# A change to a kernel

A Trainium2 kernel in raw Bass. Each change is traced through the code before it is run; then its result is given, and at the end why.

## The inputs

The reference program's inputs, by name, type and shape:

~~~text
x: float32 [16, 256, 512]
ctx_1024: float32 [16, 256, 256]
mask_BxS2_bf1: bool [16, 256]
L0_xattn_Wq: float32 [512, 2048]
L0_xattn_Wk: float32 [256, 1024]
L0_xattn_Wv: float32 [256, 1024]
L0_xattn_Wo: float32 [2048, 512]
L0_ffn_gate_w: float32 [32, 512]
L0_ffn_gate_bias: float32 [32]
L0_ffn_w1: float32 [32, 512, 256]
L0_ffn_w2: float32 [32, 256, 512]
L0_ffn_w3: float32 [32, 512, 256]
L0_ffn_shared_gate: float32 [512, 512]
L0_ffn_shared_up: float32 [512, 512]
L0_ffn_shared_down: float32 [512, 512]
~~~

## The kernel

This version passes the check below. Parts that the changes do not touch are left out, as marked.

~~~python
from contextlib import ExitStack
from itertools import groupby
import numpy as np
import concourse.bass as bass
import concourse.mybir as mybir
F32, F16, U32, U8 = mybir.dt.float32, mybir.dt.float16, mybir.dt.uint32, mybir.dt.uint8
ALU = mybir.AluOpType
ACT = mybir.ActivationFunctionType
AX = mybir.AxisListType
P = 128
B, T, D = 16, 256, 512
S, DC = 256, 256
HEADS, KV, HD = 16, 8, 128
PAIR = HEADS // KV
E, TOPK, GROUPS, TOPG = 32, 4, 4, 2
F, FS = 256, 512
ROUTE_SCALE = 2.0
# ... lines 18 to 20 left out
TB, SB, KD, KC, FB, FSB = T // P, S // P, D // P, DC // P, F // P, FS // P
# ... lines 22 to 24 left out
W_S = 64.0
X_S = 64.0
# ... lines 27 to 30 left out
HE_S = 16.0
MASKED = 1e30
LN_EPS = 1e-5
SCORE_SCALE = 1.0 / float(np.sqrt(np.float32(HD)))
GLU = 1.0 / (W_S * X_S)
EY_S = HE_S * W_S / ROUTE_SCALE
PAIR_S = 16.0
EW = KD * 2 * F + FB * D
# ... lines 39 to 49 left out
EARLY = 24
RAMP = 18
NOT_BY_POOL = (10, 11, 14, 15, 16)
BESIDE = {}
for _e in range(E):
    if _e % 8 != 7 and EARLY + len(BESIDE) < len(PIECES):
        BESIDE[_e] = EARLY + len(BESIDE)
assert EARLY + len(BESIDE) == len(PIECES)
class Split:
    def __init__(self, hi, lo):
        self.hi, self.lo = hi, lo
    def __getitem__(self, at):
        return Split(self.hi[at], self.lo[at])
# ... lines 63 to 70 left out
def build(nc, x, ctx_t, mask, mask_cols, wq, wk, wv, wo, gate_t, gate_bias, w1, w2, w3,
          shared_gate, shared_up, shared_down, out):
    stack = ExitStack()
    with stack:
# ... lines 75 to 85 left out
        xn2_rows = nc.dram_tensor("xn2_rows", (N + CAP, 2 * D), F16, kind="Internal").ap()
        x2t_kept = nc.dram_tensor("x2t_kept", (3, P, 2 * KD * T), F16, kind="Internal").ap()
        slot_table = nc.dram_tensor("slot_table", (CAP * E, 2), U32, kind="Internal").ap()
        sizes = [(KC, KV * HD), (KC, KV * HD), (KD, HEADS * HD), (HEADS, D), (SB, KV * HD), (SB, KV * HD),
# ... lines 90 to 104 left out
        sd_s = split("sd_s", [FSB, D])
        gate_s = split("gate_s", [KD, E])
        weight_in = [sbuf(f"weight_in{n}", [2048]) for n in range(2)]
        x_in = [sbuf(f"x_in{n}", [TB, D]) for n in range(2)]
        xn_half = sbuf("xn_half", [TB, 2, D], F16)
# ... lines 110 to 135 left out
        x1 = sbuf("x1", [TB, D])
        xn2_half = sbuf("xn2_half", [TB, 2, D], F16)
# ... lines 138 to 167 left out
        earlier = sbuf("earlier", [P], F16)
# ... lines 169 to 183 left out
        rows_both = [both[:, :, :, :].rearrange("p h k t -> p (h k t)")[:, 0:2 * D].rearrange(
# ... lines 185 to 191 left out
        expert_h_t = [Split(*(half[:, n * FB * P:(n + 1) * FB * P].rearrange("p (f c) -> p f c", f=FB)
                              for half in (q_t.hi, q_t.lo))) for n in range(2)]
        expert_y = [x1[:, t, :] for t in range(TB)] + [
            xn2_half[:, t, :, :].rearrange("p h d -> p (h d)").bitcast(F32) for t in range(TB)] + [
            both[:, :, :, :].rearrange("p h k t -> p (h k t)")[:, 2 * D:4 * D].bitcast(F32) for both in xn_both]
# ... lines 197 to 201 left out
            return x2t_place[LATE.index(z)] if z in LATE[:4] else xn2_both[:, :, :, :]
        def late_x2t(n):
            return Split(x2t_place[n % 4][:, 0], x2t_place[n % 4][:, 1])
        late_hidden = [hidden, mask_add[0]]
        late_h_t = [h_t, Split(*(both[:, :, :, :].rearrange("p h k s -> p (h k s)").rearrange("p (f t) -> p f t", f=FSB)
                                 for both in ctx_both))]
        pair_match = [one_hot[:, :, :, :].rearrange("p t k e -> p (t k e)").bitcast(F16)[:, n * P:(n + 1) * P]
                      for n in range(2)]
        pair_y = o_t
        scratch = picked[:, :, :, :].rearrange("p t k e -> p (t k e)")
        row_f, to_spare, hits = scratch[:, 0:E], scratch[:, E:2 * E], scratch[:, 2 * E:2 * E + 1]
        second_rows = scratch[:, 3 * E:3 * E + E // 2].bitcast(U32)
        shared_y = [[weight_in[0][:, (2 * n + t) * D:(2 * n + t + 1) * D] for t in range(TB)] for n in range(2)]
        ps_score = [bank("ps_score0"), bank("ps_score1")]
        ps_fill = [bank("ps_fill0"), bank("ps_fill1")]
        ps_head = bank("ps_head")
        ps_query = bank("ps_query")
# ... lines 219 to 225 stand in the diff
        in_ctx, in_mask, in_const, out_blank = (signal(n) for n in ("in_ctx", "in_mask", "in_const", "out_blank"))
        in_weight = [signal(f"in_weight{n}") for n in range(4)]
        xt_turned, x2t_turned, out_rows, out_xn2, in_table = (signal(n) for n in ("xt_turned", "x2t_turned", "out_rows", "out_xn2", "in_table"))
        turned = [signal(f"turned{n}") for n in range(PAIR)]
        scattered = [signal(f"scattered{n}") for n in range(2)]
        gathered = [signal(f"gathered{n}") for n in range(4)]
        in_expert = [signal(f"in_expert{n}") for n in range(AHEAD)]
        out_x2t = signal("out_x2t")
        in_x2t = [signal(f"in_x2t{n}") for n in range(3)]
        added_first, added = signal("added_first"), signal("added")
        pe_key, pe_query, pe_value, pe_score, pe_head, pe_out = (
            signal(n) for n in ("pe_key", "pe_query", "pe_value", "pe_score", "pe_head", "pe_out"))
        pe_x2t, pe_gate, pe_rank, pe_up, pe_down = (
            signal(n) for n in ("pe_x2t", "pe_gate", "pe_rank", "pe_up", "pe_down"))
        pe_rows, pe_eup, pe_eht, pe_ey = (signal(n) for n in ("pe_rows", "pe_eup", "pe_eht", "pe_ey"))
        weight_hi, xn_hi, key_hi, query_hi, value_hi, head_hi, xn2_hi, ctx_hi, norm_hi = (
            signal(n) for n in ("weight_hi", "xn_hi", "key_hi", "query_hi", "value_hi", "head_hi", "xn2_hi", "ctx_hi",
# ... lines 243 to 258 left out
        table_scaled, etanhed, ehid, scaled_y = (signal(n) for n in ("table_scaled", "etanhed", "ehid", "scaled_y"))
        dve_own, pool_own = signal("dve_own"), signal("pool_own")
        matched, pe_merged, pair_hi, pair_lo = (signal(n) for n in ("matched", "pe_merged", "pair_hi", "pair_lo"))
# ... lines 262 to 270 left out
        jobs = [by_columns("wk", wk_s, wk, KC, 0, 512, 0), by_columns("wq", wq_s, wq, KD, 0, 256, 1),
                by_columns("wv", wv_s, wv, KC, 0, 512, 2), by_columns("wq", wq_s, wq, KD, 1, 256, 3),
                by_columns("wq", wq_s, wq, KD, 2, 256, 0), by_rows("wo", wo_s, wo, PAIR, D, 0, 1),
                by_columns("wv", wv_s, wv, KC, 1, 512, 2), by_columns("wq", wq_s, wq, KD, 3, 256, 3),
                by_rows("wo", wo_s, wo, PAIR, D, 1, 0), by_columns("wk", wk_s, wk, KC, 1, 512, 1)]
        for c in range(2, KV):
            if c + 2 < KV:
                jobs.append(by_columns("wq", wq_s, wq, KD, c + 2, 256, len(jobs) % 4))
            jobs.append(by_rows("wo", wo_s, wo, PAIR, D, c, len(jobs) % 4))
# ... lines 280 to 282 left out
        jobs += [by_rows("sd", sd_s, shared_down, 2, D, n, (2, 3)[n]) for n in range(2)]
# ... lines 284 to 313 left out
        before = {}
        for bank_no, first_use in ((0, [("value", 0, 0, 1)]), (1, [("key", 0), ("value", 0, 0, 0)])):
            held = list(first_use)
            for i in range(TURNS):
                b, j = divmod(i, KV)
                filler = (second, first)[bank_no](b, j)
                if filler:
                    held.append(filler)
                if bank_no == 1 and i + 1 < TURNS:
                    held.append(("key", i + 1))
# ... lines 324 to 338 left out
        def ups(n, f):
            return FSB * (DEFER + n) + f
        def downs(n, t):
            return TB * (DEFER + n) + t
        def piece_emptied(k):
            kind, n, at = PIECES[k]
            return (hid, ups(n, at) + 1) if kind == "u" else (staged, TB * n + at + 1)
        additions = [("s", n) for n in range(1, 3)]
        add_in = {e + e % 2: (n - 1, n) for n in (4, 6) for e, k in BESIDE.items() if PIECES[k] == ("d", n, TB - 1)}
# ... lines 348 to 359 left out
        def scaled_at(e):
            return e if e % 2 else e + 2
        def sync_program(sp):
# ... lines 363 to 385 left out
            def load_mask(b):
                if b:
                    sp.wait_ge(masked, b)
                sp.dma_start(mask_in[:, :], mask[b:b + 1, :].broadcast_to([P, S])).then_inc(in_mask, 16)
# ... lines 390 to 406 left out
            def turn_xn2(z, t):
# ... lines 408 to 410 left out
                elif z:
# ... lines 412 to 421 left out
            def load_x2t(n):
                sp.wait_ge(out_x2t, 48)
                sp.wait_ge(pe_up, ups(n - 4, FSB))
# ... lines 425 to 458 left out
            sp.dma_start(bias_row[:, :], gate_bias.broadcast_to([P, E])).then_inc(in_const, 16)
# ... lines 460 to 505 left out
        def pool_program(pool):
# ... lines 507 to 558 left out
            def ctx_high(b):
# ... lines 560 to 562 left out
                pool.tensor_scalar(ctx_s[b % 2].hi, ctx_in[:, :, :], C_S, 1.0, ALU.mult, ALU.mult).then_inc(ctx_hi, 1)
# ... lines 564 to 583 left out
            def hidden_split(z, f):
# ... lines 585 to 587 left out
                pool.tensor_scalar(h_t.hi[:, f, :], hidden[:, :], 1.0, 1.0, ALU.mult, ALU.mult).then_inc(glu_hi, 1)
                pool.wait_ge(glu_hi, FSB * z + f + 1)
                pool.tensor_tensor(h_t.lo[:, f, :], hidden[:, :], h_t.hi[:, f, :], ALU.subtract).then_inc(glu_lo, 1)
            def late_split(k):
# ... lines 592 to 594 left out
                u, both, src = ups(n, f), late_h_t[n % 2], late_hidden[f % 2]
# ... lines 596 to 601 left out
                pool.tensor_scalar(both.hi[:, f, :], src[:, :], 1.0, 1.0, ALU.mult, ALU.mult).then_inc(glu_hi, 1)
                pool.wait_ge(glu_hi, u + 1)
                pool.tensor_tensor(both.lo[:, f, :], src[:, :], both.hi[:, f, :], ALU.subtract).then_inc(glu_lo, 1)
# ... lines 605 to 636 left out
            def add_rows(e):
                pool.wait_ge(scaled_y, scaled_at(e))
                pool.wait_ge(added, adds_before["x", e])
                if e % 2:
                    pool.wait_ge(matched, e // 2 + 1)
                rows = second_rows[:, e // 2:e // 2 + 1] if e % 2 else table[:, e, 0:1]
                pool.indirect_dma_start(
                    out, bass.IndirectOffsetOnAxis(ap=rows, axis=0), expert_y[e % 6], None,
# ... lines 645 to 719 left out
        def act_program(act):
            def weight_high(n):
                act.wait_ge(in_weight[jobs[n][5]], 16 * (same_buffer(n).index(n) + 1))
                act.activation(jobs[n][1].hi, weight_buf(n), ACT.Copy, scale=W_S).then_inc(weight_hi, 1)
            def key_high(i):
# ... lines 725 to 727 left out
                act.activation(k_t.hi, ps_fill[1][:, 0:S], ACT.Copy, scale=1.0 / (W_S * C_S)).then_inc(key_hi, 1)
            def query_high(i):
# ... lines 730 to 732 left out
                act.activation(q_t.hi, ps_query[:, :], ACT.Copy, scale=1.0 / (W_S * X_S)).then_inc(query_hi, 1)
            def value_high(ps, b, half, s):
# ... lines 735 to 738 left out
                act.activation(v_s[b % 2].hi[:, s, half * 512:(half + 1) * 512], ps[:, :], ACT.Copy,
                               scale=value_scale[:, n:n + 1]).then_inc(value_hi, 1)
            def xn_high(b, t):
# ... lines 742 to 744 left out
                act.activation(xn_half[:, t, 0, :], xn_full(b)[:, t, :], ACT.Copy, scale=X_S).then_inc(xn_hi, 1)
            def xn2_high(z, t):
# ... lines 747 to 752 left out
                act.activation(xn2_half[:, t, 0, :], xn2_full[:, t, :], ACT.Copy, scale=X_S).then_inc(xn2_hi, 1)
            def last_copy(t):
                act.wait_ge(pe_x2t, t + 1)
                act.activation(x2t_both(B - 1)[:, :, :, t * P:(t + 1) * P], ps_last[t].rearrange(
                    "p (h k c) -> p h k c", h=2, k=KD), ACT.Copy, scale=1.0).then_inc(last_copied, 1)
            def store_last():
                z = B - 1
                act.dma_start(xn2_rows[z * T:(z + 1) * T, :].rearrange("(t p) d -> p t d", p=P),
                              xn2_half[:, :, :, :].rearrange("p t h d -> p t (h d)")).then_inc(out_xn2, 16)
                for t in range(TB):
                    r = z * T + t * P
                    act.dma_start(out[r:r + P, :], x1[:, t, :]).then_inc(out_rows, 16)
            def piece_high(k):
                kind, n, at = PIECES[k]
                if kind == "d":
                    return
                u, both = ups(n, at), late_h_t[n % 2]
                act.wait_ge(hid, u + 1)
                act.wait_ge(glu_lo, u)
                act.wait_ge(pe_down, downs(n - 1, 0))
# ... lines 773 to 779 stand in the diff
                    act.wait_ge(hid, u)
                    act.activation(tanh_g[:, :], ps[:, 0:T], ACT.Tanh, scale=0.5 * GLU).then_inc(tanhed, 1)
                    if k in NOT_BY_POOL:
                        piece_high(k)
                else:
                    act.wait_ge(pe_down, downs(n, at) + 1)
                    if n == 2:
                        act.wait_ge(added_first, 16 * TB)
                    elif n > 2:
                        act.wait_ge(added, adds_done["s", n - 2])
                    act.activation(shared_y[n % 2][at], ps[:, :], ACT.Copy, scale=1.0 / (HS_S * W_S)).then_inc(staged, 1)
            def gate_exp_neg(ps, z):
                act.wait_ge(pe_gate, z + 1)
                act.activation(exp_neg[:, :, :], ps[:, 0:TB * E].rearrange("p (t e) -> p t e", e=E), ACT.Exp,
                               scale=-1.0 / (W_S * X_S)).then_inc(gate_exp, 1)
            def shared_tanh(ps, z, f):
# ... lines 796 to 798 left out
                act.activation(tanh_g[:, :], ps[:, 0:T], ACT.Tanh, scale=0.5 * GLU).then_inc(tanhed, 1)
            def filler(use, ps):
# ... lines 801 to 805 left out
                elif kind == "gate":
                    gate_exp_neg(ps, *at)
                elif kind == "up":
                    shared_tanh(ps, *at)
            def exps(i):
                for c in range(CELLS):
                    act.wait_ge(maxed, CELLS * i + c + 1)
                    act.activation(probs[:, c, :], probs[:, c, :], ACT.Exp, bias=neg_max[:, c:c + 1], scale=-1.0,
                                   accum_out=prob_sum[:, c:c + 1]).then_inc(exped, 1)
            def scale_last(i):
                act.wait_ge(prob_scaled, i + 1)
                c = CELLS - 1
                act.activation(probs[:, c, :], probs[:, c, :], ACT.Copy, scale=prob_scale[:, c:c + 1]).then_inc(
                    last_scaled, 1)
            def head_high(i):
# ... lines 821 to 823 left out
                act.activation(o_t.hi, ps_head[:, :], ACT.Copy, scale=1.0 / P_S).then_inc(head_hi, 1)
            def expert_high(e, part):
# ... lines 826 to 831 left out
                elif part == 2 and e >= HELD:
                    act.wait_ge(pe_ey, e - HELD + 1)
                at = slice(part * THIRD, (part + 1) * THIRD)
                act.activation(expert_w[e % HELD].hi[:, at], expert_in[e % AHEAD][:, at], ACT.Copy, scale=W_S).then_inc(
                    expert_hi[part], 1)
            def copy_rows(e):
                act.wait_ge(pe_rows, e + 1)
                if e >= 2:
                    act.wait_ge(pe_eup, e - 1)
                act.activation(rows_both[e % 2], ps_rows.rearrange("p (h k c) -> p h k c", h=2, k=KD), ACT.Copy,
                               scale=1.0).then_inc(rows_copied, 1)
            def expert_tanh(e):
                act.wait_ge(pe_eup, e + 1)
                if e:
                    act.wait_ge(ehid, e)
                act.activation(expert_tanh_g, ps_score[e % 2][:, 0:F], ACT.Tanh, scale=0.5 * GLU).then_inc(etanhed, 1)
            def expert_ht_high(e):
                act.wait_ge(pe_eht, e + 1)
                if e >= 2:
                    act.wait_ge(pe_ey, e - 1)
                act.activation(expert_h_t[e % 2].hi, ps_head[:, 0:FB * P].rearrange("p (f c) -> p f c", f=FB), ACT.Copy,
# ... lines 853 to 859 stand in the diff
                    act.wait_ge(added, adds_done["x", e - 6])
# ... lines 861 to 871 stand in the diff
                xn_high(0, t)
            for n in (0, 1):
                weight_high(n)
            key_high(0)
            weight_high(2)
            query_high(0)
            weight_high(3)
            act.wait_ge(value_scaled, 1)
            for i in range(TURNS + 1):
                b, j = divmod(i, KV)
                if i == 0:
                    for n in split_amid[0]:
                        weight_high(n)
                if i < TURNS:
                    exps(i)
                if i == 0:
                    value_high(ps_fill[1], 0, 0, 0)
                if i < TURNS:
                    filler(first(b, j), ps_fill[1])
# ... lines 891 to 896 left out
                if i == 0:
                    value_high(ps_fill[0], 0, 0, 1)
# ... lines 899 to 903 left out
                if i < TURNS:
                    filler(second(b, j), ps_fill[0])
# ... lines 906 to 918 left out
                xn2_high(z, t)
            piece(4)
            expert_high(0, 1)
            piece(5)
            for t in range(TB):
                last_copy(t)
            store_last()
            piece(6)
            gate_exp_neg(ps_fill[1], z)
            piece(7)
            expert_high(0, 2)
            for k, e, part in ((8, 1, 0), (9, 1, 1), (10, 1, 2), (11, 2, 0), (12, 2, 1), (13, 2, 2)):
                piece(k)
                expert_high(e, part)
            for k in range(14, EARLY - 1):
                piece(k)
# ... lines 935 to 941 stand in the diff
                    expert_high(e + HELD, 0)
# ... lines 943 to 949 stand in the diff
                    piece_high(BESIDE[e])
                if e + HELD < E:
# ... lines 952 to 961 stand in the diff
                dve.wait_ge(weight_hi, n + 1)
                dve.scalar_tensor_tensor(jobs[n][1].lo, weight_buf(n), W_S, jobs[n][1].hi, ALU.mult,
                                         ALU.subtract).then_inc(weight_lo, 1)
            def bn_rows(which, src, t):
                dve.bn_stats(stats[which][:, t, :], src[:, t, :]).then_inc(*own.up())
            def bn_sums(which, stats_done):
                dve.wait_ge(*own.now())
                for t in range(TB):
                    m = dve.bn_aggr(mean_var[which][:, t, :], stats[which][:, t, :])
                m.then_inc(stats_done, 1)
            def x_stats_row(b, t):
                if b == 0:
                    dve.wait_ge(in_x[0] if t else in_first, 16)
                elif t == 0:
                    dve.wait_ge(in_x[b % 2], 16 * (b // 2 + 1))
                    dve.wait_ge(x_rstd, b)
# ... lines 978 to 985 left out
            def residual(z, t):
# ... lines 987 to 989 left out
                dve.scalar_tensor_tensor(x1[:, t, :], ps_out[t][:, :], 1.0 / (V_S * W_S), x_in[z % 2][:, t, :], ALU.mult,
# ... lines 991 to 1003 left out
            def ctx_low(b):
                dve.wait_ge(ctx_hi, b + 1)
                dve.scalar_tensor_tensor(ctx_s[b % 2].lo, ctx_in[:, :, :], C_S, ctx_s[b % 2].hi, ALU.mult,
                                         ALU.subtract).then_inc(ctx_lo, 1)
            def key_low(i):
                dve.wait_ge(key_hi, i + 1)
                dve.scalar_tensor_tensor(k_t.lo, ps_fill[1][:, 0:S], 1.0 / (W_S * C_S), k_t.hi, ALU.mult,
                                         ALU.subtract).then_inc(key_lo, 1)
            def query_low(i):
                dve.wait_ge(query_hi, i + 1)
                dve.scalar_tensor_tensor(q_t.lo, ps_query[:, :], 1.0 / (W_S * X_S), q_t.hi, ALU.mult,
                                         ALU.subtract).then_inc(query_lo, 1)
            def value_low(ps, b, half, s):
                dve.wait_ge(value_hi, 4 * b + 2 * half + s + 1)
                n, cols = b * SB + s, slice(half * 512, (half + 1) * 512)
                dve.scalar_tensor_tensor(v_s[b % 2].lo[:, s, cols], ps[:, :], value_scale[:, n:n + 1],
                                         v_s[b % 2].hi[:, s, cols], ALU.mult, ALU.subtract).then_inc(value_lo, 1)
            def xn_rest(b, t):
                dve.wait_ge(xn_hi, TB * b + t + 1)
                dve.scalar_tensor_tensor(xn_half[:, t, 1, :], xn_full(b)[:, t, :], X_S, xn_half[:, t, 0, :], ALU.mult,
                                         ALU.subtract).then_inc(xn_lo, 1)
            def xn2_rest(z, t):
                dve.wait_ge(xn2_hi, TB * z + t + 1)
                dve.scalar_tensor_tensor(xn2_half[:, t, 1, :], xn2_full[:, t, :], X_S, xn2_half[:, t, 0, :], ALU.mult,
                                         ALU.subtract).then_inc(xn2_lo, 1)
            def shared_glu(ps, z, f):
                dve.wait_ge(tanhed, FSB * z + f + 1)
                dve.scalar_tensor_tensor(gated[:, :], tanh_g[:, :], 1.0, ps[:, 0:T], ALU.add, ALU.mult).then_inc(*own.up())
                dve.wait_ge(*own.now())
                if z or f:
                    dve.wait_ge(glu_lo, FSB * z + f)
                dve.scalar_tensor_tensor(hidden[:, :], gated[:, :], 0.5 * GLU * GLU * HS_S, ps[:, T:2 * T], ALU.mult,
                                         ALU.mult).then_inc(hid, 1)
            def piece(k):
# ... lines 1038 to 1044 stand in the diff
                dve.wait_ge(glu_lo, u - 1 if k else u)
                dve.scalar_tensor_tensor(late_hidden[f % 2][:, :], gated[:, :], 0.5 * GLU * GLU * HS_S, ps[:, T:2 * T],
                                         ALU.mult, ALU.mult).then_inc(hid, 1)
            def piece_rest(k):
                kind, n, f = PIECES[k]
                if kind == "d":
                    return
                both = late_h_t[n % 2]
                dve.wait_ge(glu_hi, ups(n, f) + 1)
                dve.scalar_tensor_tensor(both.lo[:, f, :], late_hidden[f % 2][:, :], 1.0, both.hi[:, f, :], ALU.mult,
                                         ALU.subtract).then_inc(glu_lo, 1)
            def add_shared(ps, z, t):
                dve.wait_ge(pe_down, TB * z + t + 1)
                dve.scalar_tensor_tensor(x1[:, t, :], ps[:, :], 1.0 / (HS_S * W_S), x1[:, t, :], ALU.mult,
                                         ALU.add).then_inc(shared_done, 1)
            def place(ps, z):
                dve.wait_ge(pe_rank, z + 1)
                dve.wait_ge(*own.now())
                dve.tensor_tensor(position[:, :, :], ps[:, 0:TB * E].rearrange("p (t e) -> p t e", e=E),
                                  taken[:, :].unsqueeze(1).broadcast_to([P, TB, E]), ALU.add).then_inc(*own.up())
                dve.wait_ge(*own.now())
                dve.tensor_tensor(taken[:, :], ps[:, TB * E:(TB + 1) * E], taken[:, :], ALU.add).then_inc(placed, 1)
            def filler(use, ps):
# ... lines 1068 to 1072 left out
                elif kind == "up":
                    shared_glu(ps, *at)
                elif kind == "rank":
                    place(ps, *at)
                elif kind == "down":
                    add_shared(ps, *at)
            def maxima(i):
# ... lines 1080 to 1085 left out
                for c in range(CELLS):
# ... lines 1087 to 1089 left out
                    dve.tensor_tensor_reduce(
                        out=probs[:, c, :], in0=ps_score[h][:, t * S:(t + 1) * S], in1=mask_add[b % 2][:, :],
                        scale=-SCORE_SCALE, scalar=3e38, op0=ALU.add, op1=ALU.min,
# ... lines 1093 to 1104 left out
            def head_low(i):
                dve.wait_ge(head_hi, i + 1)
                dve.scalar_tensor_tensor(o_t.lo, ps_head[:, :], 1.0 / P_S, o_t.hi, ALU.mult, ALU.subtract).then_inc(
# ... lines 1108 to 1110 left out
            def choose_0(z):
# ... lines 1112 to 1116 left out
                dve.tensor_tensor(biased[:, :, :], score[:, :, :], bias_row[:, :].unsqueeze(1).broadcast_to([P, TB, E]),
# ... lines 1118 to 1127 left out
            def choose_3():
                mine = group_score[:, :, :].unsqueeze(3).broadcast_to(full)
                other = group_score[:, :, :].unsqueeze(2).broadcast_to(full)
# ... lines 1131 to 1134 left out
                dve.tensor_tensor(ties[:, :, :, :], ties[:, :, :, :], lower[:, :, :].unsqueeze(1).broadcast_to(full),
# ... lines 1136 to 1144 left out
            def choose_5():
                dve.wait_ge(*own.now())
                dve.tensor_tensor(by_group, by_group, group_rank[:, :, :].rearrange("p t g -> p (t g)").unsqueeze(2)
                                  .broadcast_to([P, TB * GROUPS, EPG]), ALU.mult).then_inc(*own.up())
# ... lines 1149 to 1155 left out
            def choose_7():
# ... lines 1157 to 1159 left out
                for t in range(TB):
                    dve.tensor_tensor(one_hot[:, t, :, :], expert_no[:, :].unsqueeze(1).broadcast_to([P, TOPK, E]),
                                      chosen[:, t, :].unsqueeze(2).broadcast_to([P, TOPK, E]), ALU.is_equal).then_inc(
# ... lines 1163 to 1170 left out
            def pick(values):
                for t in range(TB):
                    dve.tensor_tensor(picked[:, t, :, :], one_hot[:, t, :, :],
                                      values[:, t, :].unsqueeze(1).broadcast_to([P, TOPK, E]), ALU.mult).then_inc(*own.up())
# ... lines 1175 to 1186 left out
            def choose_11(z):
# ... lines 1188 to 1190 left out
                dve.tensor_tensor(entry[z % 2][:, :, :, 1].bitcast(F32), weight[:, :, :],
                                  weight_inv[:, :].unsqueeze(2).broadcast_to([P, TB, TOPK]), ALU.mult).then_inc(weighed, 1)
# ... lines 1193 to 1200 left out
            def expert_low(e, part):
                dve.wait_ge(expert_hi[part], e + 1)
                at = slice(part * THIRD, (part + 1) * THIRD)
                dve.scalar_tensor_tensor(expert_w[e % HELD].lo[:, at], expert_in[e % AHEAD][:, at], W_S,
                                         expert_w[e % HELD].hi[:, at], ALU.mult, ALU.subtract).then_inc(
                    expert_lo[part], 1)
            def expert_glu(e):
                ps = ps_score[e % 2]
                dve.wait_ge(etanhed, e + 1)
                dve.scalar_tensor_tensor(expert_gated, expert_tanh_g, 1.0, ps[:, 0:F], ALU.add, ALU.mult).then_inc(
                    *own.up())
                dve.wait_ge(*own.now())
                if e:
                    dve.wait_ge(pe_eht, e)
                dve.scalar_tensor_tensor(expert_h, expert_gated, slot_weight[:, e:e + 1], ps[:, F:2 * F], ALU.mult,
                                         ALU.mult).then_inc(ehid, 1)
            def expert_ht_low(e):
                dve.wait_ge(eht_hi, e + 1)
                dve.scalar_tensor_tensor(expert_h_t[e % 2].lo, ps_head[:, 0:FB * P].rearrange("p (f c) -> p f c", f=FB),
# ... lines 1220 to 1226 stand in the diff
                dve.tensor_scalar(pair_match[m % 2], ps_head[:, FB * P:(FB + 1) * P], row_f[:, e + 1:e + 2], EY_S / PAIR_S,
                                  ALU.is_equal, ALU.mult).then_inc(*own.up())
                dve.wait_ge(*own.now())
                dve.reduce_sum(hits, pair_match[m % 2], AX.X).then_inc(*own.up())
                dve.wait_ge(*own.now())
                dve.scalar_tensor_tensor(second_rows[:, m:m + 1], hits, to_spare[:, e + 1:e + 2], row_f[:, e + 1:e + 2],
# ... lines 1233 to 1239 stand in the diff
                x_stats_row(0, t)
            x_norm(0)
            for t in range(TB):
                xn_rest(0, t)
            ctx_low(0)
            for n in (0, 1):
                weight_low(n)
            key_low(0)
            dve.wait_ge(in_const, 32)
            dve.tensor_scalar(value_scale[:, :], mask_cols_in[:, :], V_S / (W_S * C_S), None, ALU.mult).then_inc(
                value_scaled, 1)
            dve.wait_ge(value_scaled, 1)
            weight_low(2)
            query_low(0)
            weight_low(3)
            for i in range(TURNS + 1):
                b, j = divmod(i, KV)
# ... lines 1257 to 1287 left out
                if live:
                    prob_scales(i)
                    filler(first(b, j), ps_fill[1])
                else:
                    piece(1)
                if i == 0:
                    value_low(ps_fill[1], 0, 0, 0)
# ... lines 1295 to 1308 left out
                if live:
                    filler(second(b, j), ps_fill[0])
                if i + 1 < TURNS and not early_key:
                    key_low(i + 1)
                if i == 0:
                    value_low(ps_fill[0], 0, 0, 1)
# ... lines 1315 to 1363 left out
            place(ps_fill[1], z)
# ... lines 1365 to 1367 left out
            piece_rest(10)
            for k, e, part in ((11, 0, 2), (14, 1, 0), (15, 1, 1), (16, 1, 2)):
# ... lines 1370 to 1372 left out
                piece_rest(k)
# ... lines 1374 to 1380 left out
            dve.tensor_scalar(slot_weight[:, :], table[:, :, 1].bitcast(F32), 0.5 * GLU * GLU * HE_S / ROUTE_SCALE,
                              None, ALU.mult).then_inc(table_scaled, 1)
            dve.tensor_copy(row_f, table[:, :, 0]).then_inc(table_scaled, 1)
            dve.wait_ge(table_scaled, 2)
            dve.tensor_scalar(to_spare, row_f, spare_row[:, 0:1], -PAIR_S / EY_S, ALU.subtract, ALU.mult).then_inc(
                table_scaled, 1)
            for k in (21, 22, 23):
                piece(k)
            for e in range(E + 1):
                if e < E:
                    expert_glu(e)
                if e >= 1 and e - 1 + HELD < E:
                    expert_low(e - 1 + HELD, 1)
                if e in BESIDE:
                    piece(BESIDE[e])
                if e + HELD < E:
# ... lines 1397 to 1408 stand in the diff
            def products(dst, pairs, start=True, stop=True):
                for n, (a, b) in enumerate(pairs):
                    pe.matmul(dst, a.hi, b.hi, start=start and n == 0, stop=False)
                    pe.matmul(dst, a.hi, b.lo, start=False, stop=False)
                    m = pe.matmul(dst, a.lo, b.hi, start=False, stop=stop and n == len(pairs) - 1)
                return m
            def transposes(ps, src, done):
                for k, columns in enumerate(src):
                    m = pe.transpose(ps[:, k * P:(k + 1) * P], columns, ident[:, :])
                m.then_inc(done, 1)
            def query(i, h):
                b, g = divmod(i, KV)
                if h == 0:
                    pe.wait_ge(xt_turned, 16 * TB * (b + 1))
                    pe.wait_ge(weight_lo, prepared["wq", g])
                    if i:
                        pe.wait_ge(query_lo, i)
                n = (g * PAIR + h) * HD
                m = products(ps_query[:, h * T:(h + 1) * T],
# ... lines 1428 to 1430 left out
            def key(i):
# ... lines 1432 to 1436 left out
                products(ps_fill[1][:, 0:S], [(wk_s[:, k, g * HD:(g + 1) * HD], ctx_s[b % 2][:, k, :])
                                              for k in range(KC)]).then_inc(pe_key, 1)
            def value(ps, b, half, s):
                pe.wait_ge(ctx_lo, b + 1)
                pe.wait_ge(weight_lo, prepared["wv", half])
                products(ps[:, :], [(ctx_s[b % 2][:, k, s * P:(s + 1) * P], wv_s[:, k, half * 512:(half + 1) * 512])
# ... lines 1443 to 1454 left out
            def gate(ps, z):
# ... lines 1456 to 1458 left out
                for t in range(TB):
                    m = products(ps[:, t * E:(t + 1) * E],
# ... lines 1461 to 1465 left out
                    for u in range(t + 1):
                        pe.matmul(ps[:, t * E:(t + 1) * E], (earlier if u == t else ones)[:, :], uses[:, u, :],
                                  start=u == 0, stop=u == t)
                for u in range(TB):
                    m = pe.matmul(ps[:, TB * E:(TB + 1) * E], ones[:, :], uses[:, u, :], start=u == 0, stop=u == TB - 1)
                m.then_inc(pe_rank, 1)
            def up(ps, z, f):
                x2t_ready(z)
                pe.wait_ge(weight_lo, prepared["su", 1])
                for n, w in enumerate((sg_s, su_s)):
                    m = products(ps[:, n * T:(n + 1) * T],
                                 [(w[:, k, f * P:(f + 1) * P], xn2_t[:, k, :]) for k in range(KD)])
                m.then_inc(pe_up, 1)
            def down(ps, z, t):
                pe.wait_ge(glu_lo, FSB * (z + 1))
                pe.wait_ge(weight_lo, prepared["sd", 1])
# ... lines 1482 to 1489 stand in the diff
                else:
                    pe.wait_ge(*emptied(before["end", 0]))
                if kind == "u":
                    if n >= 4:
                        pe.wait_ge(in_x2t[n - 4], 16)
                    else:
                        x2t_ready(LATE[n])
                    for m_, w in enumerate((sg_s, su_s)):
                        m = products(ps[:, m_ * T:(m_ + 1) * T],
                                     [(w[:, k_, at * P:(at + 1) * P], late_x2t(n)[:, k_, :]) for k_ in range(KD)])
                    m.then_inc(pe_up, 1)
                else:
                    pe.wait_ge(glu_lo, ups(n, FSB))
                    products(ps[:, :], [(late_h_t[n % 2][:, f, at * P:(at + 1) * P], sd_s[:, f, :])
                                        for f in range(FSB)]).then_inc(pe_down, 1)
            def filler(use, ps):
# ... lines 1506 to 1512 left out
                elif kind == "gate":
                    gate(ps, *at)
                elif kind == "rank":
                    rank(ps, *at)
                elif kind == "up":
                    up(ps, *at)
                elif kind == "down":
                    down(ps, *at)
            def scores(i):
# ... lines 1522 to 1525 left out
                for h in range(PAIR):
                    for t in range(TB):
                        c = h * T + t * P
                        m = products(ps_score[h][:, t * S:(t + 1) * S], [(q_t[:, c:c + P], k_t)])
                    m.then_inc(pe_score, 1)
            def attend(i):
# ... lines 1532 to 1535 left out
                for h in range(PAIR):
                    pe.wait_ge(turned[h], 16 * (i + 1))
                    cells = slice(h * TB, (h + 1) * TB)
                    m = products(ps_head[:, h * T:(h + 1) * T].rearrange("p (c t) -> p c t", c=TB),
                                 [(v_s[b % 2][:, s, g * HD:(g + 1) * HD], p_t[s][:, cells, :]) for s in range(SB)])
                m.then_inc(pe_head, 1)
            def project(i):
# ... lines 1543 to 1547 left out
                for t in range(TB):
                    m = products(ps_out[t][:, :], [(o_t[:, h * T + t * P:h * T + (t + 1) * P], wo_s[:, g * PAIR + h, :])
                                                   for h in range(PAIR)], start=g == 0, stop=g == KV - 1)
                m.then_inc(pe_out, 1)
            def expert_rows(e):
                pe.wait_ge(gathered[e % 4], 16 * (e // 4 + 1))
                if e:
                    pe.wait_ge(rows_copied, e)
                else:
                    pe.wait_ge(placed, B)
                rows = rows_in[e % 4].rearrange("c (h p k) -> c h k p", h=2, k=KD)
                for n in range(2 * KD):
                    m = pe.transpose(ps_rows[:, n * P:(n + 1) * P], rows[:, n // KD, n % KD, :], ident_half)
                m.then_inc(pe_rows, 1)
            def expert_up(e):
                pe.wait_ge(rows_copied, e + 1)
                for part in range(2):
                    pe.wait_ge(expert_lo[part], e + 1)
                if e < 2:
                    pe.wait_ge(last_copied, e + 1)
                else:
                    pe.wait_ge(ehid, e - 1)
                w = Split(*(half[:, 0:2 * THIRD].rearrange("p (m k n) -> p k m n", m=2, k=KD)
                            for half in (expert_w[e % HELD].hi, expert_w[e % HELD].lo)))
                products(ps_score[e % 2][:, :].rearrange("p (m n) -> p m n", m=2),
                         [(rows_t[e % 2][:, k, :], w[:, k]) for k in range(KD)]).then_inc(pe_eup, 1)
            def expert_hidden(e):
# ... lines 1575 to 1588 stand in the diff
                pe.wait_ge(expert_lo[2], e + 1)
# ... lines 1590 to 1606 stand in the diff
                pe.matmul(ps_out[0][:, :], zeros[:, 0:P], zeros, start=True, stop=True)
            key(0)
            for h in range(PAIR):
                query(0, h)
            for i in range(TURNS + 1):
                b, j = divmod(i, KV)
                if i == 0:
                    filler(("value", 0, 0, 0), ps_fill[1])
                if i < TURNS:
                    scores(i)
                if i == 0:
                    filler(("value", 0, 0, 1), ps_fill[0])
                if i + 1 < TURNS:
                    query(i + 1, 0)
                if i < TURNS:
                    filler(first(b, j), ps_fill[1])
                else:
# ... lines 1624 to 1628 left out
                if i < TURNS:
                    filler(second(b, j), ps_fill[0])
# ... lines 1631 to 1635 left out
                    project(i - 1)
            z = B - 1
            for k in (3, 4, 5):
                piece(k)
            pe.wait_ge(ident_halved, 1)
            pe.wait_ge(maxed, CELLS * TURNS)
            for t in range(TB):
                last_transposed(t)
            piece(6)
            pe.wait_ge(*emptied(before["end", 1]))
            gate(ps_fill[1], z)
            for k in range(7, 11):
                piece(k)
            pe.wait_ge(gate_exp, z + 1)
            rank(ps_fill[1], z)
            for k in range(11, EARLY - 1):
                piece(k)
# ... lines 1653 to 1671 stand in the diff
        block.scalar(act_program)
        block.vector(dve_program)
        block.tensor(pe_program)
def kernel(x, ctx_1024, mask_BxS2_bf1, L0_xattn_Wq, L0_xattn_Wk, L0_xattn_Wv, L0_xattn_Wo, L0_ffn_gate_w, L0_ffn_gate_bias,
           L0_ffn_w1, L0_ffn_w2, L0_ffn_w3, L0_ffn_shared_gate, L0_ffn_shared_up, L0_ffn_shared_down):
    import concourse.bacc as bacc
    from concourse.bass_utils import run_bass_kernel_spmd
    mask = np.ascontiguousarray(mask_BxS2_bf1).view(np.uint8)
    arrays = {
        "x": np.asarray(x).reshape(N, D),
        "ctx_t": np.asarray(ctx_1024).reshape(B * S, DC).T,
        "mask": mask,
        "mask_cols": mask.reshape(B * SB, P).T,
        "wq": L0_xattn_Wq, "wk": L0_xattn_Wk, "wv": L0_xattn_Wv, "wo": L0_xattn_Wo,
        "gate_t": np.asarray(L0_ffn_gate_w).T,
        "gate_bias": np.asarray(L0_ffn_gate_bias).reshape(1, E),
        "w1": L0_ffn_w1, "w2": L0_ffn_w2, "w3": L0_ffn_w3,
# ... lines 1689 to 1693 left out
    out = nc.dram_tensor("out_rows_dram", (N + 2 * CAP, D), F32, kind="ExternalOutput").ap()
    build(nc, *args, out)
    got = run_bass_kernel_spmd(nc, [arrays], core_ids=[0])
    return got.results[0]["out_rows_dram"][:N].reshape(B, T, D)
~~~

## The check

Each version is built for the chip and then run in the instruction-level simulator with its race detector on. The run must end, and the outputs must be finite and agree with the reference within bounds. A version can fail by a data race, a semaphore race, a deadlock, NaN or inf, wrong values, a read of memory that it has not written, or a refusal by the build. The simulator fills memory that was never written with NaN and refuses most reads of bytes that still belong to an earlier tile.

## Change 1, to the kernel above

~~~diff
--- before.py
+++ after.py
@@ -219,7 +219,10 @@
         ps_out = [bank("ps_out0"), bank("ps_out1")]
         ps_last = [ps[:, :].bitcast(F16) for ps in ps_score]
         ps_rows = ps_fill[1][:, :].bitcast(F16)
-        ps_piece = [ps_fill[0], ps_query]
+        def piece_bank(k):
+            return ps_query if k % 2 and k < EARLY else ps_fill[0]
+        def y_bank(e):
+            return ps_out[1] if e % 2 else (ps_out[0], ps_query)[e // 2 % 2]
         consts = signal("consts")
         in_x = [signal(f"in_x{n}") for n in range(2)]
         in_first = signal("in_first")
@@ -773,7 +776,7 @@
                 act.activation(both.hi[:, at, :], late_hidden[at % 2][:, :], ACT.Copy, scale=1.0).then_inc(glu_hi, 1)
             def piece(k):
                 kind, n, at = PIECES[k]
-                ps = ps_piece[k % 2]
+                ps = piece_bank(k)
                 if kind == "u":
                     u = ups(n, at)
                     act.wait_ge(pe_up, u + 1)
@@ -853,7 +856,7 @@
                                scale=1.0).then_inc(eht_hi, 1)
             def scale_y(e):
                 if e % 2:
-                    act.wait_ge(pe_ey, e + 1)
+                    act.wait_ge(pair_lo, e // 2 + 1)
                 else:
                     act.wait_ge(pe_merged, e // 2 + 1)
                 if e >= 6:
@@ -861,11 +864,12 @@
                 elif e < 4:
                     act.wait_ge(out_rows, 16 * TB * B)
                     act.wait_ge(out_xn2, 16 * B)
-                act.activation(expert_y[e % 6], ps_out[e % 2][:, :], ACT.Copy, scale=1.0 / EY_S).then_inc(scaled_y, 1)
-                if e % 2:
-                    if e > 1:
-                        act.wait_ge(pe_merged, e // 2)
-                    act.activation(pair_y.hi, ps_out[1][:, :], ACT.Copy, scale=PAIR_S / EY_S).then_inc(pair_hi, 1)
+                act.activation(expert_y[e % 6], y_bank(e)[:, :], ACT.Copy, scale=1.0 / EY_S).then_inc(scaled_y, 1)
+            def pair_high(e):
+                act.wait_ge(pe_ey, e + 1)
+                if e > 1:
+                    act.wait_ge(pe_merged, e // 2)
+                act.activation(pair_y.hi, y_bank(e)[:, :], ACT.Copy, scale=PAIR_S / EY_S).then_inc(pair_hi, 1)
             act.wait_ge(consts, CONSTS)
             act.activation(prob_sum[:, 0:TB], minus_half[:, :], ACT.Exp)
             for t in range(TB):
@@ -935,7 +939,7 @@
             copy_rows(0)
             piece(EARLY - 1)
             copy_rows(1)
-            for e in range(E + 1):
+            for e in range(E + 2):
                 if e < E:
                     expert_tanh(e)
                 if e + HELD < E:
@@ -943,7 +947,7 @@
                 if e in BESIDE:
                     piece(BESIDE[e])
                 if e >= 2 and e % 2 == 0:
-                    scale_y(e - 1)
+                    pair_high(e - 1)
                 if e < E:
                     expert_ht_high(e)
                 if e in BESIDE:
@@ -952,10 +956,12 @@
                     expert_high(e + HELD, 1)
                 if e + 2 < E:
                     copy_rows(e + 2)
-                if e >= 2 and e % 2 == 0:
-                    scale_y(e - 2)
                 if HELD <= e + 2 < E:
                     expert_high(e + 2, 2)
+                if e >= 2 and e % 2 == 0:
+                    scale_y(e - 1)
+                if e >= 3 and e % 2:
+                    scale_y(e - 3)
         def dve_program(dve):
             own = Own(dve_own)
             def weight_low(n):
@@ -1038,7 +1044,7 @@
                 kind, n, f = PIECES[k]
                 if kind == "d":
                     return
-                u, ps = ups(n, f), ps_piece[k % 2]
+                u, ps = ups(n, f), piece_bank(k)
                 dve.wait_ge(tanhed, u + 1)
                 dve.scalar_tensor_tensor(gated[:, :], tanh_g[:, :], 1.0, ps[:, 0:T], ALU.add, ALU.mult).then_inc(*own.up())
                 dve.wait_ge(*own.now())
@@ -1220,7 +1226,7 @@
                                          1.0, expert_h_t[e % 2].hi, ALU.mult, ALU.subtract).then_inc(eht_lo, 1)
             def match(e):
                 m = e // 2
-                dve.wait_ge(pe_eht, e + 1)
+                dve.wait_ge(pe_eht, e + 2)
                 dve.wait_ge(table_scaled, 3)
                 if m >= 2:
                     dve.wait_ge(pe_merged, m - 1)
@@ -1233,7 +1239,7 @@
                                          ALU.mult, ALU.add).then_inc(matched, 1)
             def pair_rest(e):
                 dve.wait_ge(pair_hi, e // 2 + 1)
-                dve.scalar_tensor_tensor(pair_y.lo, ps_out[1][:, :], PAIR_S / EY_S, pair_y.hi, ALU.mult,
+                dve.scalar_tensor_tensor(pair_y.lo, y_bank(e + 1)[:, :], PAIR_S / EY_S, pair_y.hi, ALU.mult,
                                          ALU.subtract).then_inc(pair_lo, 1)
             dve.wait_ge(consts, CONSTS)
             for t in range(TB):
@@ -1397,12 +1403,12 @@
                     expert_low(e + HELD, 0)
                 if e < E:
                     expert_ht_low(e)
+                if e in BESIDE:
+                    piece_rest(BESIDE[e])
                 if e >= 2 and e % 2 == 0:
                     pair_rest(e - 2)
-                if e in BESIDE:
-                    piece_rest(BESIDE[e])
-                if e < E and e % 2 == 0:
-                    match(e)
+                if e < E and e % 2:
+                    match(e - 1)
                 if HELD <= e + 1 < E:
                     expert_low(e + 1, 2)
         def pe_program(pe):
@@ -1482,8 +1488,10 @@
                 products(ps[:, :], [(h_t[:, f, t * P:(t + 1) * P], sd_s[:, f, :]) for f in range(FSB)]).then_inc(pe_down, 1)
             def piece(k):
                 kind, n, at = PIECES[k]
-                ps = ps_piece[k % 2]
-                if k >= 2:
+                ps = piece_bank(k)
+                if k > EARLY:
+                    pe.wait_ge(*piece_emptied(k - 1))
+                elif k >= 2:
                     pe.wait_ge(*piece_emptied(k - 2))
                 elif k == 1:
                     pe.wait_ge(query_lo, TURNS)
@@ -1575,14 +1583,14 @@
                 pe.wait_ge(ehid, e + 1)
                 if e:
                     pe.wait_ge(eht_lo, e)
-                    pe.wait_ge(matched, (e + 1) // 2)
+                    pe.wait_ge(matched, e // 2)
                 else:
                     pe.wait_ge(head_lo, TURNS)
                 cols = expert_h.rearrange("c (p f) -> c f p", f=FB)
                 columns = [cols[:, f, :] for f in range(FB)]
-                if e % 2 == 0:
+                if e % 2:
                     pe.wait_ge(table_scaled, 3)
-                    columns.append(row_f[:, e:e + 1].broadcast_to([P, P]))
+                    columns.append(row_f[:, e - 1:e].broadcast_to([P, P]))
                 transposes(ps_head, columns, pe_eht)
             def expert_down(e):
                 pe.wait_ge(eht_lo, e + 1)
@@ -1590,17 +1598,19 @@
                 if e < 2:
                     pe.wait_ge(x1_done, TB * B)
                 elif e % 2:
-                    pe.wait_ge(pair_lo, e // 2)
+                    pe.wait_ge(scaled_y, scaled_at(e - 2))
+                elif e == 2:
+                    pe.wait_ge(*piece_emptied(EARLY - 1))
                 else:
-                    pe.wait_ge(scaled_y, scaled_at(e - 2))
+                    pe.wait_ge(scaled_y, scaled_at(e - 4))
                 w = expert_w[e % HELD][:, 2 * THIRD:]
-                products(ps_out[e % 2][:, :], [(expert_h_t[e % 2][:, f, :], w[:, f * D:(f + 1) * D])
+                products(y_bank(e)[:, :], [(expert_h_t[e % 2][:, f, :], w[:, f * D:(f + 1) * D])
                                                for f in range(FB)], stop=e % 2 == 1).then_inc(pe_ey, 1)
             def merge(e):
                 pe.wait_ge(matched, e // 2 + 1)
                 pe.wait_ge(pair_lo, e // 2 + 1)
-                pe.matmul(ps_out[0][:, :], pair_match[e // 2 % 2], pair_y.hi, start=False, stop=False)
-                pe.matmul(ps_out[0][:, :], pair_match[e // 2 % 2], pair_y.lo, start=False, stop=True).then_inc(pe_merged, 1)
+                pe.matmul(y_bank(e)[:, :], pair_match[e // 2 % 2], pair_y.hi, start=False, stop=False)
+                pe.matmul(y_bank(e)[:, :], pair_match[e // 2 % 2], pair_y.lo, start=False, stop=True).then_inc(pe_merged, 1)
             pe.wait_ge(consts, CONSTS)
             zeros = xn2_half[:, 0, 0, :]
             for _ in range(RAMP):
@@ -1653,19 +1663,19 @@
             expert_rows(0)
             piece(EARLY - 1)
             expert_rows(1)
-            for e in range(E + 1):
+            for e in range(E + 2):
                 if e < E:
                     expert_up(e)
+                if e >= 3 and e % 2:
+                    merge(e - 3)
                 if e in BESIDE:
                     piece(BESIDE[e])
-                if e >= 1:
+                if 1 <= e <= E:
                     expert_down(e - 1)
+                if e + 2 < E:
+                    expert_rows(e + 2)
                 if e < E:
                     expert_hidden(e)
-                if e + 2 < E:
-                    expert_rows(e + 2)
-                if e >= 2 and e % 2 == 0:
-                    merge(e - 2)
         block = stack.enter_context(nc.Block())
         block.sync(sync_program)
         block.gpsimd(pool_program)
~~~

### Trace

1. The hunks, in order.
 - `ps_piece` becomes `piece_bank(k)`: odd k below 24 use `ps_query`, all others `ps_fill[0]`. `y_bank(e)`: odd e use `ps_out[1]`; even e alternate `ps_out[0]`, `ps_query`.
 - ACT `piece` and DVE `piece` read `piece_bank(k)`.
 - ACT `scale_y`: odd e waits `pair_lo`; `pair_high` is split out and fills `pair_y.hi`.
 - ACT loop is `range(E + 2)`: `pair_high(e-1)` at even e, `scale_y(e-1)` at the end of even e, `scale_y(e-3)` at the end of odd e.
 - DVE: `match` waits `pe_eht` at e+2; `pair_rest` reads `y_bank(e + 1)`; the loop puts `piece_rest` ahead of `pair_rest` and runs `match(e-1)` at odd e.
 - PE: `piece` waits change after `EARLY`; `expert_hidden` transposes the row column at odd e and waits `matched` at `e // 2`; `expert_down` and `merge` use `y_bank`, `expert_down` with new waits; the loop is `range(E + 2)`, with merge at odd e and rows before hidden.

2. Piece banks. Pieces 2 to 24 wait `piece_emptied(k - 2)`, and k-2 has the same parity, so the same bank. Piece 24 is the first under `k >= EARLY`; its bank is `ps_fill[0]`, last held by 22, and `k > EARLY` is false, so it waits on 22. Piece 25 waits on 24, both in `ps_fill[0]`. PE, ACT and DVE all call the same function. The emptied event is `hid` (DVE's last read, after ACT's tanh) or `staged` (ACT's only read).

3. Handover of `ps_query` to experts. Its last piece is 23. `expert_down(2)` has `elif e == 2: pe.wait_ge(*piece_emptied(EARLY - 1))`, which names 23. No later piece goes there. The e=2 branch follows `e < 2` and `e % 2`, so it is reached.

4. Semaphore values of `scaled_y`. ACT order is scale_y(1) at e=2, (0) at 3, (3) at 4, (2) at 5, up to (31) at 32 and (30) at 33. Counts 1, 2, 3, 4. `scaled_at` gives 1→1, 0→2, 3→3, 2→4. The order matches, and the total of 32 matches Pool's waits in `add_rows`.

5. Bank reuse in `expert_down`. For e=3, `ps_out[1]`: waits `scaled_at(1)` = 1, so scale_y(1) is done; that waited `pair_lo` 1, hence DVE's `pair_rest(0)` is done, and that waited `pair_hi`. All three reads are complete. For e=4, `ps_out[0]`: `scaled_at(0)` = 2, scale_y(0), which waited `pe_merged` 1. For e=6, `ps_query`: `scaled_at(2)` = 4. For e=31: `scaled_at(29)` = 29, the scale at ACT trip 30; for e=30: `scaled_at(26)` = 28, scale_y(26) at trip 29. Each names the bank's last reader.

6. Do ACT and DVE meet in `ps_out[1]`? The Trainium skill's PSUM page says that two engines on one bank and quadrant collide even when both read. Sequence now: `pair_high` (ACT) → `pair_hi` → `pair_rest` (DVE) → `pair_lo` → `scale_y` (ACT). The wait `act.wait_ge(pair_lo, e // 2 + 1)` serialises them.

7. Accumulation across expert_down(even) and merge. down(0) runs at PE trip 1 with start and stop=False in `ps_out[0]`; merge(0) at trip 3. Between them PE writes `ps_out[1]` (down 1), `ps_fill[0]`, `ps_fill[1]`, `ps_score`, `ps_head`. Nothing clears the bits of `ps_out[0]`: the PSUM page limits a first matmul's clear to its own bank. down(2) into `ps_query` comes after merge(0) in trip 3; merge(2) is at trip 5 and `y_bank(2)` is `ps_query`. The last, merge(30), is at trip 33: `y_bank(30)` with 15 % 2 = 1 is `ps_query`, as down(30) used.

8. Row matching. `match(e-1)` at odd e uses m = (e-1)/2 and compares the column of `row_f[:, e - 1:e]` with `row_f[:, e+1]` of its own argument: for match(0), transposed row 0 against column 1. Expert 1's hidden put column 0 there. `pe_eht` ≥ 2 means hidden(1) is done. Overwrite: hidden(2) waits `matched` 1 and `eht_lo` 2. Hidden(3) waits `matched` 1, all matches so far. At e=31 match(30) makes `matched` 16, as merge(30) and `add_rows(31)` need. `ps_head` columns 256 to 383 fit the 512 of the bank. ACT's `expert_ht_high` precedes DVE's `ht_low` through `eht_hi`, and match follows on DVE, so no two engines share the bank.

9. `pair_match` and `pair_y` reuse. `match` with m≥2 waits `pe_merged` m-1, the merge of m-2, the same slot. `pair_high(3)` waits `pe_merged` 1 before overwriting `pair_y.hi`; `pair_rest` follows it through `pair_hi`, so `pair_y.lo` is also free.

10. Does the new order deadlock among PE, ACT, DVE? Trip 2: PE down(1), rows(4), hidden(2). rows(4) waits `rows_copied` 4, copy_rows(3) of ACT trip 1. ACT pair_high(1) waits `pe_ey` 2, met ahead of hidden(2). DVE reaches pair_rest(0) after ht_low(2) and `piece_rest`, whose `glu_hi` comes from ACT's `piece_high` of trip 2, ahead of scale_y(1). Trip 3: merge(0) needs `matched` 1 (DVE trip 1) and `pair_lo` 1 (DVE trip 2); then down(2). ACT scale_y(0) ends trip 3. Trip 4: down(3) waits scaled_y 1, from ACT trip 2. A middle trip, e=8: down(7) waits scale_y(5), ACT trip 6; pair_high(7) waits `pe_merged` 3, merge(4) at PE trip 7. No edge points forward.

11. `expert_high(e + 2, 2)` now precedes scale_y. HELD is not printed. For HELD=2 it would wait `pe_ey` e+1, down(e) at PE trip e+1; for even e that waits scale_y(e-4), ACT trip e-1, and for odd e scale_y(e-2), also trip e-1. Merge(e-2) in between waits only on DVE's pair_rest. No cycle there.

12. Pool is the open side. scale_y(1) now follows copy_rows(4) and scale_y(0) follows copy_rows(5), so gathers 4 and 5 must be issued before Pool blocks in those adds. Pool's loop is left out. Four gather semaphores and row slots allow gather(e) once rows e-4 are transposed, which is early, but the placement cannot be read. scale_y(6) waits for the add of 0, issued long before.

13. Tail. Trip 32: PE down(31) through `1 <= e <= E`; ACT pair_high(31); DVE (range to 32) pair_rest(30) makes `pair_lo` 16; ACT scale_y(31). Trip 33: merge(30), then scale_y(30) on `pe_merged` 16. The other ACT and PE calls are guarded by `e < E` forms.

14. Weighing. No fault appears in the printed lines. The riskiest access is `ps_query` taken by expert 2 while piece 23 may still be read; `pe.wait_ge(*piece_emptied(EARLY - 1))` closes it. The remaining doubt is a deadlock through Pool's unseen order. The forecast is a pass.

Verdict before the run: it passes the check (chance of passing: 80 in 100).

### Result

The version passed the check. It also gave the right result on a Trainium2 chip.

## Why change 1 passed

A near version failed with a data race:

~~~text
PsumBankConflict: PSUM bank conflict (core 0): DVE READ(ps_out1) and the earlier Activation READ(ps_out1) both use PSUM bank 7, partitions 0-31, and nothing orders them: the earlier instruction is Activation instruction #1299 and engine DVE is only synchronized with Activation instructions through #1296.
Prior Instruction I-7589 : ACT Activation wait:S[out_xn2]>=256 out=[dt.float32@x1_set+512:[[1024, 128], [1, 512]]] in=[dt.float32@ps_out1_set:[[512, 128], [1, 512]], 0, 0.001953125, 0] func=ActivationFunctionType.Copy  update:S[scaled_y]++1
[cut]
~~~

From that version to this one:

~~~diff
--- before.py
+++ after.py
@@ -857,5 +857,5 @@
             def scale_y(e):
                 if e % 2:
-                    act.wait_ge(pe_ey, e + 1)
+                    act.wait_ge(pair_lo, e // 2 + 1)
                 else:
                     act.wait_ge(pe_merged, e // 2 + 1)
@@ -957,8 +957,8 @@
                 if e + 2 < E:
                     copy_rows(e + 2)
+                if HELD <= e + 2 < E:
+                    expert_high(e + 2, 2)
                 if e >= 2 and e % 2 == 0:
                     scale_y(e - 1)
-                if HELD <= e + 2 < E:
-                    expert_high(e + 2, 2)
                 if e >= 3 and e % 2:
                     scale_y(e - 3)
@@ -1599,5 +1599,4 @@
                     pe.wait_ge(x1_done, TB * B)
                 elif e % 2:
-                    pe.wait_ge(pair_lo, e // 2)
                     pe.wait_ge(scaled_y, scaled_at(e - 2))
                 elif e == 2:
~~~

The near version broke in bank `ps_out1`, which ACT and DVE both read for each odd expert. `pair_high` reads it, `pair_rest` reads it on DVE after `pair_hi`, and then `scale_y` reads it again on ACT.

The rule is on the Trainium skill's PSUM page: two engines must not be in one bank and quadrant at once, reads against reads included. The message applies the same rule at bank 7, partitions 0-31.

In the near version the only wait of odd `scale_y` for this bank was `act.wait_ge(pe_ey, e + 1)`, so nothing placed it after `pair_rest`. The message's ACT instruction waits `S[out_xn2]>=256`, which only `e < 4` does, and writes `x1_set+512`, which is `expert_y[1]`. So it is `scale_y(1)`. The DVE partner's own text is cut, but in the printed expert loop only `pair_rest` reads this bank on DVE, and `pair_rest(2)` waits `pair_hi` 2, which ACT raises after `scale_y(1)`; that leaves `pair_rest(0)`.

Here `act.wait_ge(pair_lo, e // 2 + 1)` makes `scale_y(1)` wait for `pair_lo` 1, raised by `pair_rest(0)`. That also lets PE drop `pe.wait_ge(pair_lo, e // 2)`: before `expert_down(3)` rewrites the bank, `scaled_at(1)` = 1 already implies `pair_lo` 1. Putting the old ACT wait back into this version is not run.

The trace in hindsight. The forecast was right. Step 6 decided it, and step 5 carried the same wait into bank reuse.

Step 11, "waits only on DVE's pair_rest", is false: `merge` also has `pe.wait_ge(matched, e // 2 + 1)`. Step 13, "guarded by `e < E` forms", is false for the pieces, which stand under `if e in BESIDE`; its keys are all below E. Step 14 ranked the `ps_query` handover riskiest, while the near run broke in `ps_out1`.

Step 12 rested on Pool's left-out loop and guessed at gather placement; step 11 assumed a value for HELD. The pass settles both deadlock doubts for this build. The chip run separately gave the right result.

To carry over. When a PSUM read is split off and moved later on its engine, check that it waits for the other engine's read of that bank, not just for the matmul that filled it. When a wait is dropped as implied, follow the remaining semaphore back to that same read.
